# A change to a kernel

A Trainium2 kernel in Tile for eight cores. Each change is traced through the code before it is run; then its result is given, and at the end why.

## The inputs

From the reference program:

~~~python
kernel_name = 'mk_vit_tower_d1_tok_img768_r4_74b49c'
~~~

The reference program's inputs, by name, type and shape, before any split over the cores:

~~~text
x: bfloat16 [64, 3, 224, 224]
L0_tok_w_proj: bfloat16 [768, 192]
L0_tok_b_proj: bfloat16 [192]
L0_tok_ln_gamma: bfloat16 [192]
L0_tok_ln_beta: bfloat16 [192]
L0_attn_w_qkv: bfloat16 [192, 576]
L0_attn_w_proj: bfloat16 [192, 192]
L0_attn_b_proj: bfloat16 [192]
L0_ffn_w1: bfloat16 [12, 192]
L0_ffn_w2: bfloat16 [3072, 12]
L0_ffn_w_mfc: bfloat16 [3072, 192]
L0_ffn_w_proj: bfloat16 [192, 3072]
~~~

## The kernel

This version passes the check below.

~~~python
from itertools import islice
import concourse.bass as bass
from concourse import mybir
from concourse.kernels.custom_comms.operand import get_peer_info
from concourse.libnrt import PhysicalAddress, logical_to_physical_core_id
F32 = mybir.dt.float32
BF = mybir.dt.bfloat16
HF = mybir.dt.float16
I16 = mybir.dt.int16
U32 = mybir.dt.uint32
A = mybir.AluOpType
AF = mybir.ActivationFunctionType
AX = mybir.AxisListType
PSUM = bass.MemoryType.PSUM
NG = 2
NB = 4
TT = 7
GT = TT * 128
E = 192
NF = 24
NJ = 6
EPS = 1e-5
NTOK = 196.0
KTOP = 768.0
ITERS = 5
TH = 7
TP = 0
def input_shard_spec():
    return {"x": (("core_a", "core_b", "hbm"), None, None, None)}
def kernel(tc, ins, outs):
    nc = tc.nc
    out = outs[0]
    x = ins["x"]
    V, S, G, P = nc.vector, nc.scalar, nc.gpsimd, nc.tensor
    with (
        tc.sbuf_pool(name="const", bufs=1) as cp,
        tc.sbuf_pool(name="grp", bufs=2) as gp,
        tc.sbuf_pool(name="wrk", bufs=3) as wp,
        tc.psum_pool(name="acc", bufs=2) as pa,
        tc.psum_pool(name="rot", bufs=4) as ps,
        tc.psum_pool(name="sel", bufs=1) as pk,
        tc.tile_pool(name="dram", bufs=1, space=bass.MemoryType.DRAM) as dp,
    ):
        cnt = [0]
        def small(dt=F32):
            cnt[0] += 1
            return ps.tile([128, 512 if dt == F32 else 1024], dt, tag="rot", name=f"sm{cnt[0]}")
        def side(dt=F32):
            cnt[0] += 1
            return pa.tile([128, 512 if dt == F32 else 1024], dt, tag="acc", name=f"sd{cnt[0]}")
        def tiny(dt=F32, g=0):
            cnt[0] += 1
            return pk.tile([128, 512 if dt == F32 else 1024], dt, tag=f"sel{g}", name=f"tn{cnt[0]}")
        table = dp.tile([3072, 2 * E], BF, name="table")
        XR = cp.tile([128, 3 * 10752], BF, name="XR")
        X = XR[0:112, 0:10752].rearrange("p (c f) -> p c f", c=3)
        Xp = XR[0:112, 10752:21504].rearrange("p (c w f) -> p c w f", c=3, w=14)
        pT = XR[:, 21504:32256].rearrange("p (k t b j) -> p k t b j", k=6, t=TT, b=8)
        wpj = [XR[:, i * 3072:(i + 1) * 3072].rearrange("p (n t) -> p t n", t=NF) for i in range(2)]
        mT = XR[:, 21504:27648].rearrange("p (t k n) -> p t k n", t=NF, k=2)
        wm = XR[:, 27648:32256].rearrange("p (t e) -> p t e", t=NF)
        wtok = cp.tile([128, 6, E], BF, name="wtok")
        gam = cp.tile([128, E], BF, name="gam")
        bet = cp.tile([128, E], BF, name="bet")
        btok = cp.tile([128, E], BF, name="btok")
        bprj = cp.tile([128, E], BF, name="bprj")
        wqkv = cp.tile([128, 2, 576], BF, name="wqkv")
        wpA = cp.tile([128, E], BF, name="wpA")
        wpB = cp.tile([128, E], BF, name="wpB")
        w1n = cp.tile([12, E], BF, name="w1n")
        w2n = cp.tile([128, 288], BF, name="w2n")
        ids = []
        for dt, nm_ in ((BF, "idb"), (HF, "idh"), (F32, "idf")):
            t = cp.tile([128, 128], dt, name=nm_)
            G.memset(t[:], 0.0)
            G.affine_select(out=t[:], in_=t[:], compare_op=A.not_equal, fill=1.0, base=0,
                            pattern=[[-1, 128]], channel_multiplier=1)
            ids.append(t)
        idb, idh, idf = ids
        epst = cp.tile([128, 1], F32, name="epst")
        V.memset(epst[:], EPS)
        scr = cp.tile([128, 1], F32, name="scr")
        S.activation(out=scr[:], in_=epst[:], func=AF.Sqrt)
        for c in range(3):
            for hf in range(2):
                eng = nc.scalar if hf else nc.sync
                eng.dma_start(out=X[hf * 56:(hf + 1) * 56, c, :],
                              in_=x[hf * 4:hf * 4 + 4, c, :, :].rearrange("b (p y) w -> b p (y w)", y=16))
        warm = cp.tile([128, 512], BF, name="warm")
        V.memset(warm[:], 0.0)
        wps = pa.tile([128, 512], F32, tag="acc", name="wps")
        for i in range(15):
            P.matmul(wps[:], lhsT=warm[:, 0:128], rhs=warm[:], start=True, stop=True)
        G.memset(btok[:], 0.0)
        G.memset(bprj[:], 0.0)
        G.memset(wqkv[0:64, 1, :], 0.0)
        nc.scalar.dma_start(out=wtok[:], in_=ins["L0_tok_w_proj"][:].rearrange("(k p) e -> p k e", p=128))
        nc.sync.dma_start(out=btok[0:1, :], in_=ins["L0_tok_b_proj"][:].unsqueeze(0))
        nc.sync.dma_start(out=gam[:], in_=ins["L0_tok_ln_gamma"][:].partition_broadcast(128))
        nc.sync.dma_start(out=bet[:], in_=ins["L0_tok_ln_beta"][:].partition_broadcast(128))
        nc.sync.dma_start(out=wqkv[:, 0, :], in_=ins["L0_attn_w_qkv"][0:128, :])
        nc.sync.dma_start(out=wqkv[64:128, 1, :], in_=ins["L0_attn_w_qkv"][128:192, :])
        nc.sync.dma_start(out=wpA[:], in_=ins["L0_attn_w_proj"][0:128, :])
        for hh in range(2):
            nc.sync.dma_start(out=wpB[hh * 64:(hh + 1) * 64, :], in_=ins["L0_attn_w_proj"][128:192, :])
        nc.sync.dma_start(out=bprj[0:1, :], in_=ins["L0_attn_b_proj"][:].unsqueeze(0))
        nc.sync.dma_start(out=w1n[:], in_=ins["L0_ffn_w1"][:, :])
        nc.sync.dma_start(out=w2n[:], in_=ins["L0_ffn_w2"][:].rearrange("(n t) j -> n (t j)", t=NF))
        nc.sync.dma_start(out=table[:, 0:E], in_=ins["L0_ffn_w_mfc"][:, :])
        G.memset(pT[:, :, :, :, 28:32].rearrange("p k t b j -> p (k t b) j"), 0.0)
        ones = cp.tile([128, 128], BF, name="ones")
        G.memset(ones[:], 0.0)
        G.memset(ones[0:1, :], 1.0)
        ohf = cp.tile([128, NB], F32, name="ohf")
        G.memset(ohf[:], 1.0)
        G.affine_select(out=ohf[:], in_=ohf[:], compare_op=A.is_ge, fill=0.0, base=0,
                        pattern=[[-32, NB]], channel_multiplier=1)
        G.affine_select(out=ohf[:], in_=ohf[:], compare_op=A.is_ge, fill=0.0, base=27,
                        pattern=[[32, NB]], channel_multiplier=-1)
        oh = cp.tile([128, NB], HF, name="oh")
        V.tensor_copy(oh[:], ohf[:])
        xTs, yAs, yBs, sxs, pls = [], [], [], [], []
        for g in range(NG):
            t = cp.tile([128, 2, GT], HF, name=f"xT{g}")
            G.memset(t[0:64, 1, :], 0.0)
            xTs.append(t)
            t = cp.tile([128, GT], BF, name=f"yA{g}")
            G.memset(t[:], 0.0)
            yAs.append(t)
            t = cp.tile([128, GT], BF, name=f"yB{g}")
            G.memset(t[:], 0.0)
            yBs.append(t)
            t = cp.tile([128, 2, NB], HF, name=f"sx{g}")
            G.memset(t[:], 0.0)
            sxs.append(t)
            t = cp.tile([128, 2, NB], F32, name=f"pl{g}")
            G.memset(t[:], 0.0)
            pls.append(t)
        wmts = []
        for i in range(4):
            t = cp.tile([128, 4, 128], BF, name=f"wmt{i}")
            wmts.append(t)
        w1T = cp.tile([128, 2, 8, 12], F32, name="w1T")
        G.memset(w1T[:], 0.0)
        w2b = cp.tile([96, 3, 128], F32, name="w2b")
        wpT = cp.tile([128, NF, E], BF, name="wpT")
        def prep_small():
            t = tiny(BF)
            P.transpose(out=t[:, 0:12], in_=w1n[:, 0:128], identity=idb[0:12, 0:12])
            P.transpose(out=t[:, 12:24], in_=w1n[:, 64:192], identity=idb[0:12, 0:12])
            V.tensor_copy(w1T[:, 0, :, :], t[:, 0:12].unsqueeze(1).broadcast_to([128, 8, 12]))
            V.tensor_copy(w1T[64:128, 1, :, :], t[64:128, 12:24].unsqueeze(1).broadcast_to([64, 8, 12]))
            t = tiny(BF)
            for q in range(3):
                P.transpose(out=t[0:96, q * 128:(q + 1) * 128], in_=w2n[:, q * 96:(q + 1) * 96], identity=idb[:])
            S.copy(w2b[:], t[0:96, 0:384].rearrange("p (q n) -> p q n", q=3))
            t = tiny()
            for c0, rhs in ((0, None), (128, all1[:, 0:4])):
                for u in range(NF):
                    w = w2n[:, u * 12:(u + 1) * 12]
                    r = w if rhs is None else rhs
                    P.matmul(t[0:12, c0:c0 + r.shape[-1]], lhsT=w, rhs=r, start=(u == 0), stop=(u == NF - 1))
            V.tensor_scalar(out=gram[:], in0=t[0:12, 0:12], scalar1=1.0 / 3072, scalar2=None, op0=A.mult)
            V.tensor_scalar(out=wsum[:], in0=t[0:12, 128:129], scalar1=1.0 / 3072, scalar2=None, op0=A.mult)
        def prep_wp():
            for i in range(6):
                t = side(BF)
                for u in range(4):
                    for k in range(2):
                        P.transpose(out=t[:, u * E + k * 64:u * E + k * 64 + 128], in_=wpj[k][:, 4 * i + u, :],
                                    identity=idb[:])
                S.copy(wpT[:, 4 * i:4 * i + 4, :], t[:, 0:768].rearrange("p (t e) -> p t e", t=4))
                if i % 3 == 2:
                    a, b = 4 * i - 8, 4 * i + 4
                    nc.sync.dma_start(out=table[:, E:2 * E].rearrange("(n t) e -> n t e", t=NF)[:, a:b, :],
                                      in_=wpT[:, a:b, :])
                yield
        def prep_mT():
            for i in range(6):
                t = side(BF)
                for u in range(4):
                    for k in range(2):
                        P.transpose(out=t[:, (2 * u + k) * 128:(2 * u + k + 1) * 128],
                                    in_=wm[:, 4 * i + u, k * 64:k * 64 + 128], identity=idb[:])
                eng = V.tensor_copy if i % 2 else S.copy
                eng(mT[:, 4 * i:4 * i + 4, :, :].rearrange("p t k n -> p (t k n)"), t[:])
                yield
        def rstd_of(mv, n, tag):
            sd = wp.tile([128, n], F32, tag=tag + "sd", name=tag + "sd")
            S.activation(out=sd[:], in_=mv[:, :, 1], func=AF.Sqrt, bias=epst[:])
            rs = wp.tile([128, n], F32, tag=tag + "rs", name=tag + "rs")
            V.reciprocal(rs[:], sd[:])
            nm = wp.tile([128, n], F32, tag=tag + "nm", name=tag + "nm")
            V.scalar_tensor_tensor(out=nm[:], in0=mv[:, :, 0], scalar=-1.0, in1=rs[:], op0=A.mult, op1=A.mult)
            return rs, nm
        def stats(src, mv, k):
            st = wp.tile([128, 6], F32, tag="bst", name="bst")
            V.bn_stats(out=st[:], in_=src)
            V.bn_aggr(out=mv[:, k, :], in_=st[:])
        def patches():
            for c in range(3):
                V.tensor_copy(Xp[:, c, :, :].rearrange("p w (y x) -> p w y x", x=16),
                              X[:, c, :].rearrange("p (y w x) -> p w y x", y=16, w=14))
                for h in range(2):
                    k = c * 2 + h
                    for w in range(2):
                        t = small(BF)
                        for t7 in range(TT):
                            P.transpose(out=t[:, t7 * 112:(t7 + 1) * 112],
                                        in_=Xp[:, c, w * 7 + t7, h * 128:(h + 1) * 128], identity=idb[0:112, 0:112])
                        eng = V.tensor_copy if (2 * k + w) % 3 == 0 else S.copy
                        eng(pT[:, k, :, :, w:28:2],
                            t[:, 0:784].rearrange("p (t b j) -> p t b j", t=TT, b=8))
                        wps = side()
                        P.matmul(wps[0:112, :], lhsT=idb[0:112, 0:112], rhs=X[:, c, 0:512], start=True, stop=True)
                        yield
        def tok(g, h, alloc):
            for u in range(4):
                tl = [t for t in (2 * u, 2 * u + 1) if t < TT]
                n = len(tl)
                z = alloc()
                for i, t in enumerate(tl):
                    zo = z[:, i * E:(i + 1) * E]
                    for k in range(6):
                        P.matmul(zo, lhsT=pT[:, k, t, 4 * g:4 * g + 4, :].rearrange("p b j -> p (b j)"),
                                 rhs=wtok[:, k, :], start=(k == 0), stop=False)
                    P.matmul(zo, lhsT=ones[:], rhs=btok[:], start=False, stop=True)
                mv = wp.tile([128, n, 2], F32, tag=f"mvz{n}", name="mvz")
                for i in range(n):
                    stats(z[:, i * E:(i + 1) * E], mv, i)
                rs, nm = rstd_of(mv, n, f"z{n}")
                hu = h[:, 2 * u:2 * u + n, :]
                for i in range(n):
                    S.activation(out=h[:, 2 * u + i, :], in_=z[:, i * E:(i + 1) * E], func=AF.Identity,
                                 scale=rs[:, i:i + 1], bias=nm[:, i:i + 1])
                eng = G if g else V
                eng.tensor_tensor(out=hu, in0=hu, in1=gam[:].unsqueeze(1).broadcast_to([128, n, E]), op=A.mult)
                eng.tensor_tensor(out=hu, in0=hu, in1=bet[:].unsqueeze(1).broadcast_to([128, n, E]), op=A.add)
                yield
        def norm_T(g, src, xn, xT, alloc):
            for t0, n in ((0, 4), (4, 3)):
                mv = wp.tile([128, n, 2], F32, tag=f"mvn{n}", name="mvn")
                for i in range(n):
                    stats(src[:, t0 + i, :], mv, i)
                rs, nm = rstd_of(mv, n, f"n{n}")
                tp = alloc(HF)
                for i in range(n):
                    if i % 2:
                        S.activation(out=xn[:, t0 + i, :], in_=src[:, t0 + i, :], func=AF.Identity,
                                     scale=rs[:, i:i + 1], bias=nm[:, i:i + 1])
                    else:
                        V.tensor_scalar(out=xn[:, t0 + i, :], in0=src[:, t0 + i, :], scalar1=rs[:, i:i + 1],
                                        scalar2=nm[:, i:i + 1], op0=A.mult, op1=A.add)
                    P.transpose(out=tp[:, i * 128:(i + 1) * 128], in_=xn[:, t0 + i, 0:128], identity=idh[:])
                    P.transpose(out=tp[:, 512 + i * 128:512 + (i + 1) * 128], in_=xn[:, t0 + i, 64:192],
                                identity=idh[:])
                c0, c1 = t0 * 128, (t0 + n) * 128
                S.copy(xT[:, 0, c0:c1], tp[:, 0:n * 128])
                (S.copy if g else V.tensor_copy)(xT[64:128, 1, c0:c1], tp[64:128, 512:512 + n * 128])
                yield
        def toks(xT, kb, b0, nb):
            return xT[:, kb, :].rearrange("p (t b j) -> p t b j", t=TT, b=NB)[:, :, b0:b0 + nb, 0:28]
        def sums(xn, dst, sc, alloc):
            sp = alloc()
            for b, (c0, c1) in enumerate(((0, 128), (64, 192))):
                for t in range(TT):
                    P.matmul(sp[0:c1 - c0, b * NB:(b + 1) * NB], lhsT=xn[:, t, c0:c1], rhs=oh[:],
                             start=(t == 0), stop=(t == TT - 1))
            V.tensor_scalar(out=dst[:, 0, :], in0=sp[:, 0:NB], scalar1=sc, scalar2=None, op0=A.mult)
            V.tensor_scalar(out=dst[64:128, 1, :], in0=sp[64:128, NB:2 * NB], scalar1=sc, scalar2=None, op0=A.mult)
        def attn(g, h, h2, xn, xT):
            def asums():
                sx = sxs[g]
                sums(xn, sx, 1.0, small)
                sqk = small()
                for qk in range(2):
                    for kb in range(2):
                        P.matmul(sqk[:, qk * 6:qk * 6 + 4], lhsT=wqkv[:, kb, qk * E:qk * E + 128], rhs=sx[:, kb, :],
                                 start=(kb == 0), stop=(kb == 1))
                for qk in range(2):
                    for pr in range(2):
                        for kb in range(2):
                            P.matmul(sqk[pr * 64:(pr + 1) * 64, qk * 6 + 4:qk * 6 + 6],
                                     lhsT=wqkv[:, kb, qk * E + 128:(qk + 1) * E], rhs=sx[:, kb, 2 * pr:2 * pr + 2],
                                     start=(kb == 0), stop=(kb == 1))
                ssum = wp.tile([128, 2, 6], F32, tag="ssum", name="ssum")
                V.tensor_copy(ssum[:], sqk[:, 0:12].rearrange("p (a i) -> p a i", a=2))
                ssp = wp.tile([128, 6], F32, tag="ssp", name="ssp")
                V.tensor_tensor(out=ssp[:], in0=ssum[:, 0, :], in1=ssum[:, 1, :], op=A.mult)
                return ssp
            def im(ap, i):
                return ap.rearrange("p (t b j) -> p t b j", t=TT, b=2)[:, :, i, :]
            def mm(pr):
                cnt[0] += 1
                qkv = [small() for _ in range(3)]
                for m in (1, 0, 2):
                    for kb in range(2):
                        if pr < 2:
                            P.matmul(qkv[m][:, 0:392], lhsT=wqkv[:, kb, m * E:m * E + 128], rhs=toks(xT, kb, 2 * pr, 2),
                                     start=(kb == 0), stop=(kb == 1))
                        else:
                            for p2 in range(2):
                                P.matmul(qkv[m][p2 * 64:(p2 + 1) * 64, 0:392], lhsT=wqkv[:, kb, m * E + 128:(m + 1) * E],
                                         rhs=toks(xT, kb, 2 * p2, 2), start=(kb == 0), stop=(kb == 1))
                return [t[:, 0:392] for t in qkv]
            def ew1(pr, q, k, v):
                base = 2 * pr
                k2 = wp.tile([128, 392], BF, tag="k2", name="k2")
                jk = wp.tile([128, 392], BF, tag="jk", name="jk")
                for i in range(2):
                    S.activation(out=im(k2[:], i), in_=im(k, i), func=AF.Square,
                                 accum_out=ssq[:, 1, base + i:base + i + 1])
                for i in range(2):
                    S.activation(out=im(jk[:], i), in_=im(q, i), func=AF.Square,
                                 accum_out=ssq[:, 0, base + i:base + i + 1])
                y1 = wp.tile([128, 392], BF, tag="y1", name="y1")
                V.tensor_tensor(out=y1[:], in0=q, in1=k2[:], op=A.mult)
                return y1
            def ew2(pr, v, y1):
                base = 2 * pr
                sl = slice(base, base + 2)
                pp = wp.tile([128, 2, 2], F32, tag="pp", name="pp")
                S.activation(out=pp[:], in_=ssq[:, :, sl], func=AF.Sqrt)
                t1 = wp.tile([128, 2], F32, tag="t1", name="t1")
                V.scalar_tensor_tensor(out=t1[:], in0=pp[:, 0, :], scalar=NTOK, in1=pp[:, 1, :], op0=A.mult, op1=A.mult)
                V.tensor_tensor(out=t1[:], in0=t1[:], in1=ssp[:, sl], op=A.add)
                V.tensor_tensor(out=t1[:], in0=t1[:], in1=pp[:, 1, :], op=A.mult)
                sc = wp.tile([128, 2], F32, tag="sc", name="sc")
                V.reciprocal(sc[:], t1[:])
                vs = wp.tile([128, 392], BF, tag="vs", name="vs")
                for i in range(2):
                    S.activation(out=im(vs[:], i), in_=im(v, i), func=AF.Copy, scale=sc[:, i:i + 1])
                v4 = vs[:].rearrange("p (t b j) -> p t b j", t=TT, b=2)
                y4 = y1[:].rearrange("p (t b j) -> p t b j", t=TT, b=2)
                for p2 in range(2):
                    if pr < 2 and p2:
                        continue
                    r = slice(0, 128) if pr < 2 else slice(p2 * 64, (p2 + 1) * 64)
                    b0 = 2 * pr if pr < 2 else 2 * p2
                    dst = (yA if pr < 2 else yB)[r, :].rearrange("p (t b j) -> p t b j", t=TT, b=NB)
                    V.tensor_tensor(out=dst[:, :, b0:b0 + 2, 0:28], in0=v4[r], in1=y4[r], op=A.mult)
            yA, yB = yAs[g], yBs[g]
            ssq = wp.tile([128, 2, 6], F32, tag="ssq", name="ssq")
            a0 = mm(0)
            yield
            y0 = ew1(0, *a0)
            yield
            a1 = mm(1)
            yield
            ssp = asums()
            yield
            y1_ = ew1(1, *a1)
            yield
            ew2(0, a0[2], y0)
            yield
            a2 = mm(2)
            yield
            ew2(1, a1[2], y1_)
            yield
            y2_ = ew1(2, *a2)
            yield
            ew2(2, a2[2], y2_)
            yield
            for u in range(4):
                tl = [t for t in (2 * u, 2 * u + 1) if t < TT]
                n = len(tl)
                z = small()
                for i, t in enumerate(tl):
                    zo = z[:, i * E:(i + 1) * E]
                    P.matmul(zo, lhsT=yA[:, t * 128:(t + 1) * 128], rhs=wpA[:], start=True, stop=False)
                    P.matmul(zo, lhsT=yB[:, t * 128:(t + 1) * 128], rhs=wpB[:], start=False, stop=False)
                    if u % 2:
                        P.matmul(zo, lhsT=idh[:], rhs=h[:, t, :], start=False, stop=False)
                    P.matmul(zo, lhsT=ones[:], rhs=bprj[:], start=False, stop=True)
                zv = z[:, 0:n * E].rearrange("p (t e) -> p t e", t=n)
                if u % 2:
                    S.copy(h2[:, 2 * u:2 * u + n, :], zv)
                else:
                    V.tensor_tensor(out=h2[:, 2 * u:2 * u + n, :], in0=zv, in1=h[:, 2 * u:2 * u + n, :], op=A.add)
                yield
        def topk(g, xn, idxl, NI, mkf):
            pl = pls[g]
            sums(xn, pl, 1.0 / NTOK, lambda: tiny(g=g))
            yield
            rp = tiny(g=g)
            for b in range(2):
                P.matmul(rp[0:96, 0:NB], lhsT=w1T[:, b, :, :].rearrange("p c j -> p (c j)"), rhs=pl[:, b, :],
                         start=(b == 0), stop=(b == 1))
            rl = wp.tile([96, 8, NB], F32, tag=f"rl{g}", name="rl", bufs=2)
            V.scalar_tensor_tensor(out=rl[:], in0=rp[0:96, 0:NB].unsqueeze(1).broadcast_to([96, 8, NB]), scalar=0.0,
                                   in1=kmask[:], op0=A.max, op1=A.mult)
            r12 = rl[0:12, 0, :]
            yield
            cps = tiny(g=g)
            def logits(q):
                P.matmul(cps[:, q * 32:(q + 1) * 32], lhsT=w2b[:, q, :], rhs=rl[:].rearrange("p c b -> p (c b)"),
                         start=True, stop=True)
            mo = side()
            P.matmul(mo[0:12, 0:NB], lhsT=gram[:], rhs=r12, start=True, stop=True)
            logits(0)
            ur = wp.tile([12, 2, NB], F32, tag=f"ur{g}", name="ur", bufs=2)
            V.tensor_scalar(out=ur[:, 0, :], in0=r12, scalar1=wsum[:], scalar2=None, op0=A.mult)
            V.tensor_tensor(out=ur[:, 1, :], in0=mo[0:12, 0:NB], in1=r12, op=A.mult)
            m2 = side()
            P.matmul(m2[:, 0:2 * NB], lhsT=all1f[:], rhs=ur[:].rearrange("p a b -> p (a b)"), start=True, stop=True)
            logits(1)
            logits(2)
            mu = wp.tile([128, NB], F32, tag=f"mu{g}", name="mu", bufs=2)
            V.tensor_copy(mu[:], m2[:, 0:NB])
            mq = wp.tile([128, NB], F32, tag=f"mq{g}", name="mq", bufs=2)
            V.tensor_tensor(out=mq[:], in0=mu[:], in1=mu[:], op=A.mult)
            vr = wp.tile([128, NB], F32, tag=f"vr{g}", name="vr", bufs=2)
            V.scalar_tensor_tensor(out=vr[:], in0=m2[:, NB:2 * NB], scalar=1.00001, in1=mq[:], op0=A.mult, op1=A.subtract)
            sd = wp.tile([128, NB], F32, tag=f"tsd{g}", name="tsd", bufs=2)
            S.activation(out=sd[:], in_=vr[:], func=AF.Sqrt, bias=tiny_eps[:])
            ck = wp.tile([128, 96], F32, tag=f"ck{g}", name="ck", bufs=1)
            V.tensor_tensor(out=ck[:], in0=cps[:, 0:96], in1=tbi[:], op=A.add)
            yield
            def each(ap, n):
                return ap.unsqueeze(1).broadcast_to([128, n, NB])
            th = wp.tile([128, TH, NB], F32, tag=f"th{g}", name="th", bufs=2)
            V.tensor_tensor(out=th[:], in0=ckm[:], in1=each(sd[:], TH), op=A.mult)
            V.tensor_tensor(out=th[:], in0=th[:], in1=each(mu[:], TH), op=A.add)
            lo = wp.tile([128, NB], F32, tag=f"lo{g}", name="lo", bufs=2)
            ks = wp.tile([128, ITERS, TH, NB], F32, tag=f"ks{g}", name="ks", bufs=1)
            c3 = ck[:].rearrange("p (t b) -> p t b", b=NB)
            for it in range(ITERS):
                last = it == ITERS - 1
                ge = wp.tile([128, TH, NF, NB], BF, tag=f"ge{g}", name="ge", bufs=1)
                for eng, k0, k1 in ((G, 0, TP), (V, TP, TH)):
                    if k1 > k0:
                        eng.tensor_tensor(out=ge[:, k0:k1, :, :], in0=c3.unsqueeze(1).broadcast_to([128, k1 - k0, NF, NB]),
                                          in1=th[:, k0:k1, :].unsqueeze(2).broadcast_to([128, k1 - k0, NF, NB]), op=A.is_ge)
                if it == 0:
                    V.scalar_tensor_tensor(out=lo[:], in0=sd[:], scalar=-0.5777, in1=mu[:], op0=A.mult, op1=A.add)
                    V.tensor_tensor(out=ks[:].rearrange("p i k b -> p (i k) b"),
                                    in0=cks[:].rearrange("p i k b -> p (i k) b"), in1=each(sd[:], ITERS * TH), op=A.mult)
                cs = tiny(g=g)
                for t in range(NF):
                    P.matmul(cs[:, 0:TH * NB], lhsT=all1[:], rhs=ge[:, :, t, :], start=(t == 0), stop=(t == NF - 1))
                if last:
                    base = wp.tile([128, NB], F32, tag=f"lob{g}", name="lob", bufs=2)
                    V.scalar_tensor_tensor(out=base[:], in0=sd[:], scalar=-1e-6, in1=lo[:], op0=A.mult, op1=A.add)
                else:
                    bs = wp.tile([128, TH, NB], F32, tag=f"bs{g}", name="bs", bufs=2)
                    V.tensor_tensor(out=bs[:], in0=ks[:, it + 1, :, :], in1=each(lo[:], TH), op=A.add)
                yield
                gm = wp.tile([128, TH, NB], F32, tag=f"gm{g}", name="gm", bufs=2)
                V.scalar_tensor_tensor(out=gm[:], in0=cs[:, 0:TH * NB].rearrange("p (k b) -> p k b", b=NB), scalar=KTOP - 0.5,
                                       in1=each(ks[:, it, 0, :], TH), op0=A.is_ge, op1=A.mult)
                up = wp.tile([128, NB], F32, tag=f"up{g}", name="up", bufs=2)
                V.tensor_reduce(out=up[:], in_=gm[:].rearrange("p k b -> p b k"), axis=AX.X, op=A.add)
                lo2 = wp.tile([128, NB], F32, tag=f"lo{g}", name="lo", bufs=2)
                if not last:
                    th = wp.tile([128, TH, NB], F32, tag=f"th{g}", name="th", bufs=2)
                    V.tensor_tensor(out=th[:], in0=bs[:], in1=each(up[:], TH), op=A.add)
                    V.tensor_tensor(out=lo2[:], in0=lo[:], in1=up[:], op=A.add)
                else:
                    V.tensor_tensor(out=lo2[:], in0=base[:], in1=up[:], op=A.add)
                lo = lo2
            mkT = wp.tile([128, 96], BF, tag=f"mkT{g}", name="mkT", bufs=1)
            m3 = mkT[:].rearrange("p (t b) -> p t b", b=NB)
            V.tensor_tensor(out=m3, in0=c3, in1=each(lo[:], NF), op=A.is_ge)
            tp = tiny(BF, g=g)
            P.transpose(out=tp[0:96, 0:128], in_=mkT[:], identity=idb[:])
            rc = wp.tile([128, NB], BF, tag=f"rc{g}", name="rc", bufs=2)
            with nc.allow_low_precision(reason="integers up to 24 are exact in bf16"):
                V.tensor_reduce(out=rc[:], in_=mkT[:].rearrange("p (t b) -> p b t", b=NB), axis=AX.X, op=A.add)
            mk = wp.tile([96, 128], BF, tag=f"mk{g}", name="mk", bufs=1)
            V.tensor_copy(mk[:], tp[0:96, 0:128])
            mp = tiny(g=g)
            rk = mp[:, 0:96]
            P.matmul(rk, lhsT=lst[:], rhs=rc[:].unsqueeze(1).broadcast_to([128, NF, NB]), start=True, stop=False)
            P.matmul(rk, lhsT=mk[:], rhs=tri[:], start=False, stop=True)
            yield
            if mkf is not None:
                V.scalar_tensor_tensor(out=mkf[:], in0=rk, scalar=KTOP - 0.5, in1=mkT[:], op0=A.is_lt, op1=A.mult)
            p1 = wp.tile([128, NF, NI], I16, tag=f"p1{NI}", name="p1", bufs=1)
            V.scalar_tensor_tensor(out=p1[:], in0=rk.rearrange("p (t b) -> p t b", b=NB)[:, :, 0:NI], scalar=32.0,
                                   in1=mkT[:].rearrange("p (t b) -> p t b", b=NB)[:, :, 0:NI], op0=A.add, op1=A.mult)
            ai = wp.tile([128, NF * NI, 2], I16, tag=f"ai{NI}", name="ai", bufs=1)
            V.tensor_scalar(out=ai[:], in0=p1[:].rearrange("p t b -> p (t b)").unsqueeze(2).broadcast_to([128, NF * NI, 2]),
                            scalar1=31, scalar2=None, op0=A.bitwise_and)
            bi = wp.tile([128, NF, NI], I16, tag=f"bi{NI}", name="bi", bufs=1)
            V.tensor_scalar(out=bi[:], in0=p1[:], scalar1=5, scalar2=None, op0=A.logical_shift_right)
            lp = tiny(g=g)
            H = NF // 2
            for hf in range(2):
                Boh = wp.tile([128, H, 24, NI], HF, tag=f"Boh{hf}{NI}", name="Boh", bufs=1)
                Aoh = wp.tile([128, H * NI, 32], HF, tag=f"Aoh{hf}{NI}", name="Aoh", bufs=1)
                V.tensor_tensor(out=Boh[:], in0=bi[:, hf * H:(hf + 1) * H, :].unsqueeze(2).broadcast_to([128, H, 24, NI]),
                                in1=ioB[:, :, 0:NI].unsqueeze(1).broadcast_to([128, H, 24, NI]), op=A.is_equal)
                V.tensor_tensor(out=Boh[:], in0=Boh[:],
                                in1=fid[:, hf * H:(hf + 1) * H, 0:NI].unsqueeze(2).broadcast_to([128, H, 24, NI]), op=A.mult)
                V.tensor_tensor(out=Aoh[:].rearrange("p i (a d) -> p i a d", d=2),
                                in0=ai[:, hf * H * NI:(hf + 1) * H * NI, :].unsqueeze(2).broadcast_to([128, H * NI, 16, 2]),
                                in1=ioA[:].rearrange("p (a d) -> p a d", d=2).unsqueeze(1).broadcast_to([128, H * NI, 16, 2]),
                                op=A.is_equal)
                for t in range(H):
                    P.matmul(lp[0:32 * NI, 0:24 * NI], lhsT=Aoh[:, NI * t:NI * t + NI, :].rearrange("p i a -> p (i a)"),
                             rhs=Boh[:, t, :, :].rearrange("p b i -> p (b i)"), start=(hf == 0 and t == 0),
                             stop=(hf == 1 and t == H - 1))
            yield
            lv = lp[:, 0:24 * NI].rearrange("p (q j i) -> p q j i", q=4, j=NJ)
            for i in range(NI):
                for q in range(4):
                    src = lv[i * 32:(i + 1) * 32, q, :, i]
                    dst = idxl[q * 32:(q + 1) * 32, i, :]
                    V.tensor_scalar(out=dst, in0=src, scalar1=1536.0, scalar2=None, op0=A.add)
            yield
        def gather(idxl, imgs):
            n = len(imgs)
            for j in range(NJ):
                gt = gp.tile([128, n, 2 * E], BF, tag=f"G{n}", name="G", bufs=14 if n == 2 else NJ)
                for i, b in enumerate(imgs):
                    G.indirect_dma_start(out=gt[:, i, :], out_offset=None, in_=table[:, :],
                                         in_offset=bass.IndirectOffsetOnAxis(ap=idxl[:, b, j:j + 1], axis=0))
                yield gt
        def place(imgs):
            if len(imgs) == 2:
                return [(c, c % 2, 4 * (c // 2) + u, u // 2, u % 2) for u in range(4) for c in range(4)
                        if 4 * (c // 2) + u < TT]
            return [(c, 0, 2 * c + u, 0, u) for u in range(2) for c in range(4) if 2 * c + u < TT]
        def ffn_init(imgs, h2, acc=None):
            if acc is None:
                acc = [pa.tile([128, 512], F32, tag="acc", name=f"acc{k}") for k in range(len(imgs))]
            for c, i, t7, k, u in place(imgs):
                P.matmul(acc[k][c * 32:(c + 1) * 32, u * E:(u + 1) * E], lhsT=idh[:, imgs[i] * 32:(imgs[i] + 1) * 32],
                         rhs=h2[:, t7, :], start=(u == 0), stop=False, skip_group_check=True, tile_position=(0, c * 32))
            return acc
        def ffn_proj(imgs, acc, hid, ws, last):
            for c, i, t7, k, u in place(imgs):
                P.matmul(acc[k][c * 32:c * 32 + 28, u * E:(u + 1) * E], lhsT=hid[:, i, t7 * 28:(t7 + 1) * 28], rhs=ws[i],
                         start=False, stop=last, skip_group_check=True, tile_position=(0, c * 32))
        def ffn_out(imgs, acc, O):
            if len(imgs) == 1:
                V.tensor_copy(O[:, 0:E], acc[0][:, 0:E])
                S.copy(O[0:96, E:2 * E], acc[0][0:96, E:2 * E])
            else:
                V.tensor_copy(O[:, 0:2 * E], acc[0][:, 0:2 * E])
                S.copy(O[0:64, 2 * E:4 * E], acc[1][0:64, 0:2 * E])
                S.copy(O[64:128, 2 * E:3 * E], acc[1][64:128, 0:E])
        def sparse_steps(base, imgs, h2, xT, gts, O, done):
            n = len(imgs)
            cell = {}
            def T(j):
                gt = gts[j]
                wmt = wmts[(base + j) % 4]
                t = small(BF)
                for k in range(2):
                    for i in range(n):
                        P.transpose(out=t[:, (n * k + i) * 128:(n * k + i + 1) * 128], in_=gt[:, i, 64 * k:64 * k + 128],
                                    identity=idb[:])
                V.tensor_copy(wmt[:, 0:2 * n, :].rearrange("p k f -> p (k f)"), t[:, 0:n * 256])
            def M(j):
                wmt = wmts[(base + j) % 4]
                hid = cell[j] = wp.tile([128, n, 196], BF, tag=f"hid{n}", name="hid", bufs=5)
                f = small()
                for i in range(n):
                    for kb in range(2):
                        P.matmul(f[:, i * 196:(i + 1) * 196], lhsT=wmt[:, n * kb + i, :],
                                 rhs=toks(xT, kb, imgs[i], 1)[:, :, 0, :], start=(kb == 0), stop=(kb == 1))
                S.activation(out=hid[:].rearrange("p i n -> p (i n)"), in_=f[:, 0:n * 196], func=AF.Relu)
            def R(j):
                if j == 0:
                    cell["acc"] = ffn_init(imgs, h2)
                ffn_proj(imgs, cell["acc"], cell[j], [gts[j][:, i, E:2 * E] for i in range(n)], j == NJ - 1)
                if j == NJ - 1:
                    ffn_out(imgs, cell["acc"], O)
                    done()
            return [(T, M, R, j) for j in range(NJ)]
        def dense_pre(b, xT, hu):
            for t in range(0, NF, 2):
                f = small()
                for u in range(2):
                    for kb in range(2):
                        P.matmul(f[:, u * 196:(u + 1) * 196], lhsT=mT[:, t + u, kb, :], rhs=toks(xT, kb, b, 1)[:, :, 0, :],
                                 start=(kb == 0), stop=(kb == 1))
                S.activation(out=hu[t][0][:, hu[t][1]:hu[t][1] + 2, :], in_=f[:, 0:392].rearrange("p (t n) -> p t n", t=2), func=AF.Relu)
                yield
        def dense_steps(b, h2, hu, mkf, O, bank, done):
            cell = {}
            mk = mkf[:].rearrange("p (t b) -> p t b", b=NB)
            def M(t):
                hid = cell[t] = wp.tile([128, 2, 196], BF, tag="hidd", name="hid", bufs=5)
                for u in range(2):
                    src = hu[t + u][0][:, hu[t + u][1], :]
                    if u:
                        S.activation(out=hid[:, u, :], in_=src, func=AF.Copy, scale=mk[:, t + u, b:b + 1])
                    else:
                        V.tensor_scalar(out=hid[:, u, :], in0=src, scalar1=mk[:, t + u, b:b + 1], scalar2=None, op0=A.mult)
            def R(t):
                if t == 0:
                    cell["acc"] = ffn_init([b], h2, [tiny(g=bank)])
                for u in range(2):
                    ffn_proj([b], cell["acc"], cell[t][:, u:u + 1, :], [wpT[:, t + u, :]], t + u == NF - 1)
                if t == NF - 2:
                    ffn_out([b], cell["acc"], O)
                    done()
            return [(M, R, None, t) for t in range(0, NF, 2)]
        def staged(steps, lags):
            n = (len(steps) + 1) // 2
            for k in range(n + lags[-1]):
                for stage, lag in enumerate(lags):
                    if 0 <= k - lag < n:
                        for i in range(2 * (k - lag), min(2 * (k - lag) + 2, len(steps))):
                            steps[i][stage](steps[i][3])
                    yield
        def urgent(ge):
            while True:
                with tc.high_priority():
                    try:
                        next(ge)
                    except StopIteration:
                        return
                yield
        def merge(gens, plan):
            for c in plan:
                next(gens[c], None)
            for ge in gens.values():
                for _ in ge:
                    pass
        def run(*gens):
            gens = list(gens)
            while gens:
                for ge in list(gens):
                    try:
                        next(ge)
                    except StopIteration:
                        gens.remove(ge)
        recv = XR[0:112, 0:7 * NG * TT * E].rearrange("p (r g f) -> p r g f", r=7, g=NG)
        ov = out[:, :, :].rearrange("(r g i) (q t) e -> (i q) r g (t e)", g=NG, i=NB, t=TT)
        UNITS = (((0, 1), (2, 3)), ((2,), (3,), (0, 1)))
        PLAN = "kppkppkppppccfkpppkpppkpppkssspkppksssppppppkkgddddsssddddsssddddddsssddddddsssddddddsss"
        DENSE = ((1, (2,)), (1, (3,)))
        st = []
        for g in range(NG):
            d = dict(h=gp.tile([128, TT, E], HF, tag="h", name="h"), h2=gp.tile([128, TT, E], HF, tag="h2", name="h2"),
                     xn=gp.tile([128, TT, E], HF, tag="xn", name="xn"), xm=gp.tile([128, TT, E], HF, tag="xm", name="xm"),
                     idxl=gp.tile([128, NB, NJ], U32, tag="idxl", name="idxl"),
                     O={u: gp.tile([128, 2 * len(u) * E], BF, tag=f"O{u[0]}", name="O") for u in UNITS[g]})
            st.append(d)
        def front1(g, alloc):
            d = st[g]
            yield from tok(g, d["h"], alloc)
            yield from norm_T(g, d["h"], d["xn"], xTs[g], alloc)
        def front2(g):
            d = st[g]
            yield from attn(g, d["h"], d["h2"], d["xn"], xTs[g])
            yield from norm_T(g, d["h2"], d["xm"], xTs[g], small)
        def phys(arm, r):
            lg = arm.logical - arm.logical % 8 + r
            return PhysicalAddress.from_phys(logical_to_physical_core_id(lg, arm.node_id_4), node_id=arm.node_id_4)
        def pieces(unit):
            n = len(unit)
            w = 2 * n * E
            return [(b, (c * n + i) * 32, c * w, min(w, TT * E - c * w)) for i, b in enumerate(unit) for c in range(4 // n)]
        def deliver(cc, k, g, units, first):
            imgs = sorted(b for u in units for b in u)
            i0, i1 = imgs[0], imgs[-1] + 1
            for arm in tc.SwitchCoreId([mybir.EngineType.Pool, mybir.EngineType.SP], n=512):
                rank = arm.logical % 8
                if rank == 0:
                    if first:
                        cc.wait_entry_barrier(synchronizes=[recv])
                    for u in units:
                        for b, p0, c0, w in pieces(u):
                            nc.sync.dma_start(out=ov[b * 28:(b + 1) * 28, 0, g, c0:c0 + w], in_=st[g]["O"][u][p0:p0 + 28, 0:w])
                    np_ = sum(len(pieces(u)) for u in units)
                    tot = np_ * sum(bin(get_peer_info(phys(arm, r), arm.pa).peer_dma_mask).count("1") for r in range(1, 8))
                    cc.wait_inc(cc.sems[k], tot, acquire=[recv[i0 * 28:i1 * 28, :, g, :]])
                    nc.sync.dma_start(out=ov[i0 * 28:i1 * 28, 1:8, g, :], in_=recv[i0 * 28:i1 * 28, :, g, :])
                else:
                    dst = phys(arm, 0)
                    pi = get_peer_info(arm.pa, dst)
                    for u in units:
                        for b, p0, c0, w in pieces(u):
                            cc.remote_dma(recv[b * 28:(b + 1) * 28, rank - 1, g, c0:c0 + w], st[g]["O"][u][p0:p0 + 28, 0:w],
                                          remote_sem=cc.sems[k], pid=dst.pnc, routing_id=dst.rid,
                                          dma_engine_mask=pi.peer_dma_mask)
        run(patches())
        run(front1(0, small))
        def later(n, ge):
            for _ in range(n):
                yield
            yield from ge
        run(front2(0), later(2, front1(1, side)))
        pb4 = cp.tile([96, NB], F32, name="pb4")
        V.tensor_reduce(out=pb4[:], in_=idf[0:96, 0:96].rearrange("p (t b) -> p b t", b=NB), axis=AX.X, op=A.add)
        bones = cp.tile([96, 24, NB], BF, name="bones")
        G.tensor_copy(bones[:], pb4[:].unsqueeze(1).broadcast_to([96, 24, NB]))
        tri = cp.tile([96, 96], BF, name="tri")
        G.affine_select(out=tri[:], in_=bones[:].rearrange("p t b -> p (t b)"), compare_op=A.is_gt, fill=0.0, base=0,
                        pattern=[[1, 96]], channel_multiplier=-1)
        lst = cp.tile([128, 128], BF, name="lst")
        G.memset(lst[:], 1.0)
        G.affine_select(out=lst[:], in_=lst[:], compare_op=A.is_gt, fill=0.0, base=0,
                        pattern=[[1, 128]], channel_multiplier=-1)
        pc8 = cp.tile([96, 8], F32, name="pc8")
        V.tensor_reduce(out=pc8[:], in_=idf[0:96, 0:96].rearrange("p (c j) -> p c j", j=12), axis=AX.X, op=A.add)
        kmask = cp.tile([96, 8, NB], F32, name="kmask")
        G.tensor_copy(kmask[:], pc8[:].unsqueeze(2).broadcast_to([96, 8, NB]))
        io7 = cp.tile([128, TH, NB], F32, name="io7")
        G.iota(io7[:], pattern=[[1, TH], [0, NB]], base=1, channel_multiplier=0, allow_small_or_imprecise_dtypes=True)
        cks = cp.tile([128, ITERS, TH, NB], F32, name="cks")
        for it in range(ITERS):
            G.tensor_scalar(out=cks[:, it, :, :], in0=io7[:], scalar1=2.3105 / (TH + 1) ** (it + 1), scalar2=None, op0=A.mult)
        ckm = cp.tile([128, TH, NB], F32, name="ckm")
        G.tensor_scalar(out=ckm[:], in0=cks[:, 0, :, :], scalar1=-0.5777, scalar2=None, op0=A.add)
        tiny_eps = cp.tile([128, 1], F32, name="tiny_eps")
        G.memset(tiny_eps[:], 1e-36)
        tbi = cp.tile([128, 96], F32, name="tbi")
        G.iota(tbi[:], pattern=[[1, 96]], base=0, channel_multiplier=96, allow_small_or_imprecise_dtypes=True)
        G.tensor_scalar(out=tbi[:], in0=tbi[:], scalar1=-1e-25, scalar2=None, op0=A.mult)
        all1 = cp.tile([128, 128], BF, name="all1")
        G.memset(all1[:], 1.0)
        all1f = cp.tile([12, 128], F32, name="all1f")
        G.memset(all1f[:], 1.0)
        gram = cp.tile([12, 12], F32, name="gram")
        wsum = cp.tile([12, 1], F32, name="wsum")
        ioA = cp.tile([128, 32], I16, name="ioA")
        G.iota(ioA[:], pattern=[[1, 32]], base=0, channel_multiplier=0)
        ioB = cp.tile([128, 24, NB], I16, name="ioB")
        G.iota(ioB[:], pattern=[[1, 24], [0, NB]], base=1, channel_multiplier=0)
        fid = cp.tile([128, NF, NB], HF, name="fid")
        fidf = cp.tile([128, NF, NB], F32, name="fidf")
        G.iota(fidf[:], pattern=[[1, NF], [0, NB]], base=-1536, channel_multiplier=NF, allow_small_or_imprecise_dtypes=True)
        G.tensor_copy(fid[:], fidf[:])
        prep_small()
        for k in range(2):
            nc.sync.dma_start(out=XR[:, k * 3072:(k + 1) * 3072], in_=ins["L0_ffn_w_proj"][64 * k:64 * k + 128, :])
        nc.sync.dma_start(out=wm[:, :, :], in_=ins["L0_ffn_w_mfc"][:, :].rearrange("(n t) e -> n t e", t=NF))
        mkf = [None, cp.tile([128, 96], F32, name="mkf")]
        top0 = topk(0, st[0]["xm"], st[0]["idxl"], 4, mkf[0])
        run(islice(urgent(top0), 9), front2(1))
        run(prep_wp())
        run(prep_mT())
        hux = cp.tile([128, 14, 196], BF, name="hux")
        hud = [XR[:, 18816:18816 + 12 * 196].rearrange("p (t n) -> p t n", n=196),
               XR[:, 27648:27648 + 22 * 196].rearrange("p (t n) -> p t n", n=196)]
        hus = {}
        for (g, u), hd, n, x0 in zip(DENSE, hud, (12, 22), (0, 12)):
            hus[g, u] = [(hd, t) if t < n else (hux, t - n + x0) for t in range(NF)]
        with tc.collective(replica_groups=[list(range(8))], shared_outs=[recv], sems=6) as cc:
            sparse = [(g, u) for g in range(NG) for u in UNITS[g] if (g, u) not in DENSE]
            gts = {}
            made = [0]
            def fin(g, u):
                k = made[0]
                made[0] += 1
                deliver(cc, k, g, (u,), k == 0)
            def steps_of(g, u, bank=0):
                O = st[g]["O"][u]
                done = lambda: fin(g, u)
                if (g, u) in DENSE:
                    return dense_steps(u[0], st[g]["h2"], hus[g, u], mkf[g], O, bank, done)
                return sparse_steps(sparse.index((g, u)) * NJ, u, st[g]["h2"], xTs[g], gts.setdefault((g, u), []), O, done)
            def fetch(group):
                for g, u in sparse:
                    if g == group:
                        gts.setdefault((g, u), []).extend(gather(st[g]["idxl"], u))
                return
                yield
            gens = {
                "k": urgent(topk(1, st[1]["xm"], st[1]["idxl"], 2, mkf[1])),
                "p": (None for g, u in DENSE for _ in dense_pre(u[0], xTs[g], hus[g, u])),
                "c": top0,
                "f": fetch(0),
                "g": fetch(1),
                "s": staged([x for g, u in sparse for x in steps_of(g, u)], (0, 1, 2)),
                "d": staged([x for n, (g, u) in enumerate(DENSE) for x in steps_of(g, u, n)], (0, 1)),
            }
            with tc.manual_schedule(engines={mybir.EngineType.PE}):
                merge(gens, PLAN)
~~~

## The check

Each version is built for the chip and then run in the instruction-level simulator with its race detector on. The run must end, and the outputs must be finite and agree with the reference within bounds. A version can fail by a data race, a semaphore race, a deadlock, NaN or inf, wrong values, a read of memory that it has not written, or a refusal by the build. The simulator fills memory that was never written with NaN and refuses most reads of bytes that still belong to an earlier tile. Tile gives a tile its slot at its first write; tiles of one tag take their slots in the order in which the code first writes them, while other ready work may be reordered; a deadlock over slots is found when the kernel is built.

## Change 1, to the kernel above

~~~diff
--- before.py
+++ after.py
@@ -24,7 +24,7 @@
 KTOP = 768.0
 ITERS = 5
 TH = 7
-TP = 0
+TP = (2, 0)
 def input_shard_spec():
     return {"x": (("core_a", "core_b", "hbm"), None, None, None)}
 def kernel(tc, ins, outs):
@@ -182,8 +182,7 @@
                     for k in range(2):
                         P.transpose(out=t[:, (2 * u + k) * 128:(2 * u + k + 1) * 128],
                                     in_=wm[:, 4 * i + u, k * 64:k * 64 + 128], identity=idb[:])
-                eng = V.tensor_copy if i % 2 else S.copy
-                eng(mT[:, 4 * i:4 * i + 4, :, :].rearrange("p t k n -> p (t k n)"), t[:])
+                S.copy(mT[:, 4 * i:4 * i + 4, :, :].rearrange("p t k n -> p (t k n)"), t[:])
                 yield
         def rstd_of(mv, n, tag):
             sd = wp.tile([128, n], F32, tag=tag + "sd", name=tag + "sd")
@@ -427,7 +426,7 @@
             for it in range(ITERS):
                 last = it == ITERS - 1
                 ge = wp.tile([128, TH, NF, NB], BF, tag=f"ge{g}", name="ge", bufs=1)
-                for eng, k0, k1 in ((G, 0, TP), (V, TP, TH)):
+                for eng, k0, k1 in ((G, 0, TP[g]), (V, TP[g], TH)):
                     if k1 > k0:
                         eng.tensor_tensor(out=ge[:, k0:k1, :, :], in0=c3.unsqueeze(1).broadcast_to([128, k1 - k0, NF, NB]),
                                           in1=th[:, k0:k1, :].unsqueeze(2).broadcast_to([128, k1 - k0, NF, NB]), op=A.is_ge)
@@ -631,7 +630,7 @@
         recv = XR[0:112, 0:7 * NG * TT * E].rearrange("p (r g f) -> p r g f", r=7, g=NG)
         ov = out[:, :, :].rearrange("(r g i) (q t) e -> (i q) r g (t e)", g=NG, i=NB, t=TT)
         UNITS = (((0, 1), (2, 3)), ((2,), (3,), (0, 1)))
-        PLAN = "kppkppkppppccfkpppkpppkpppkssspkppksssppppppkkgddddsssddddsssddddddsssddddddsssddddddsss"
+        PLAN = "kpkpkppcCfppkppppkppppkppppksssppkssskpppppkkgsssddddsssddddsssddddddsssddddddsssddddddsss"
         DENSE = ((1, (2,)), (1, (3,)))
         st = []
         for g in range(NG):
@@ -765,6 +764,7 @@
                 "k": urgent(topk(1, st[1]["xm"], st[1]["idxl"], 2, mkf[1])),
                 "p": (None for g, u in DENSE for _ in dense_pre(u[0], xTs[g], hus[g, u])),
                 "c": top0,
+                "C": urgent(top0),
                 "f": fetch(0),
                 "g": fetch(1),
                 "s": staged([x for g, u in sparse for x in steps_of(g, u)], (0, 1, 2)),
~~~

### Trace

1. Hunks, in order.
 - `TP = (2, 0)`: a pair in place of 0; no memory.
 - `prep_mT`: all six PSUM "acc" tiles are evacuated into `mT` by `S.copy`.
 - `TP[g]`: for g=0, GpSimd writes `ge[:, 0:2]` and VectorE `ge[:, 2:7]` (tag ge0, bufs=1).
 - `PLAN`: new trace order of k, p, c, C, f, g, s, d.
 - `"C": urgent(top0)`: a second driver of the same generator.

2. Is any use of `TP` still scalar? The only use is the loop header, inside `topk(g, ...)`, where g is 0 or 1. For g=0 the ranges are (0,2) and (2,7), covering 7; for g=1, (0,0) is skipped by `if k1 > k0` and V takes (0,7). Every byte of `ge` is written before the 24 matmuls read `ge[:, :, t, :]`.

3. Is the GpSimd operation legal? `c3` views `ck`, `th` and `ge` are all SBUF tiles from `wp`; PSUM, forbidden to GpSimd in the Trainium skill's GPSIMD page, is not touched. Shapes are [128,2,24,4] for output and both broadcasts. Inputs are fp32, output 0/1 in bf16, exact. The Trainium skill does not list compare operators for this engine's elementwise instruction; that leaves a small doubt about acceptance.

4. Is the new pair of writers ordered? `ge` has one slot; trip 1's G and V writes both need trip 0's matmuls finished, a tracked tile release. The two writes hit disjoint k. G reads `th[:, 0:2]`, written by V, a cross-engine dependency Tile waits on. `th` has two slots; each new `th` follows `cs`, which follows the G write. Trip 4 writes no new `th`. On the G queue no later operation is needed by these compares, so no cycle appears.

5. `S.copy` for odd i: t is [128,1024] bf16 PSUM, output is SBUF `mT[:, 4i:4i+4]`, 4·2·128=1024. ScalarE may read PSUM in any dtype, and i=0,2,4 already have this form. Closed.

6. Do c and C advance top0 correctly? `topk` yields: sums 1, `rl` 2, `ck` 3, iterations 4 to 8, rank 9, `lp` 10, `idxl` 11. `islice(urgent(top0), 9)` leaves it at yield 9; the discarded `urgent` calls `next(ge)` rather than delegating, so its closing does not close top0. Then c reaches 10 and C reaches 11, writing all four images of `idxl` under high priority, before f. At the final drain c ends top0 and C catches `StopIteration`. The indices exist before the gathers.

7. k count: 3 before cC, then 4, 5, 6, 7, 8 (after the first sss), 9 (after the second), 10, 11 directly before g. `mkf` is written in resume 10 and `idxl` of group 1 in resume 11. Both precede g and every d. p count is 4, 6, 10, 14, 18, 20, 25; `dense_pre` has 12·2=24 yields, and `next(gens[c], None)` absorbs the extra. All `hus` are written before d.

8. s: 18 steps give n=9 and 11 groups of three yields. Two groups run before g, touching T(0..3) and M(0,1), all from group 0's tiles. Group 7 is the first to need group 1's `gts`, and is after g. The plan gives 8 groups; three drain.

9. Can the gathers lock? Tag G2 has 14 slots; f takes 12, g six more, so four wait on R(0) to R(3). R(0), R(1) are in group 3, now right after g; R(2), R(3) in group 4. Their predecessors on PE need only group 0 gathers and V/S evacuations. `deliver` comes later. No cycle.

10. PSUM slots: `mo` and `m2` take "acc" at k3, before s; unit 0 takes both slots at group 3 and frees them at group 5, before unit 1 at group 6. Dense bank 0 uses sel0 after top0's `lp` was read in C; bank 1 uses sel1 after k11. d count is 4+4+6+6+6=26 = 13·2. `hid` tags hold four tiles at most between M and R against five slots.

11. Delivery order: unit 0 now ends at group 5, with d at 8; dense 0 ends at d14. So `made` gives semaphore 0 to sparse unit 0 and 1 to dense 0, reversed from before. Every core traces the same order, each delivery has its own `cc.sems[k]`, five of six, and `first` still follows k==0. `tot` uses the same unit's `pieces` on both sides. `recv` ends at column 18816, where `hud[0]` begins, so no overlap.

12. No step found a fault. The riskiest new access is the GpSimd write of `ge[:, 0:2]`, closed by the disjoint `TP[g]` ranges and tile dependencies; the C handoff is closed by the count of 9+1+1 yields. The forecast is a pass, with residual doubt over the compare's acceptance on GpSimd and scheduling.

Verdict before the run: it passes the check (chance of passing: 87 in 100).

### Result

The version was refused by the build.

~~~text
AssertionError: tensor_tensor on nc.gpsimd: is_ge with in0 dt.float32, in1 dt.float32 and out dt.bfloat16 has no Pool-engine datapath: with a floating-point out the Pool engine runs only pow, or add, subtract and mult on floating-point inputs (neuron-cc: NCC_IBIR766 "the Pool engine only supports pow/add/subtract/mult for float TensorTensor", or NCC_IXCG966 / NCC_IXCG083 when in0 is a 32- or 64-bit integer); use nc.vector.tensor_tensor
~~~

## Trying a fix

The message refuses a `tensor_tensor` on `nc.gpsimd` with op `is_ge`, float32 inputs and bfloat16 output: with a floating-point output the Pool engine runs only pow, add, subtract and mult. The probe compare in `topk` is that instruction: `c3` and `th` are F32 and `ge` is BF. While `TP = 0`, the range (0, 0) failed `if k1 > k0`, so `G` never issued it. `TP = (2, 0)` gives `G` the range (0, 2) for group 0. Step 3 named this as a doubt, not as a fault. A repair has to give `G` a supported operation and still leave 0 or 1 in `ge[:, 0:2]`. Subtracting on `G`, then testing the sign on `V` in place, keeps the split and needs no new tile. Setting `TP` back to zero would undo it. No other printed `G` elementwise call compares.

~~~diff
--- before.py
+++ after.py
@@ -430,5 +430,9 @@
                     if k1 > k0:
                         eng.tensor_tensor(out=ge[:, k0:k1, :, :], in0=c3.unsqueeze(1).broadcast_to([128, k1 - k0, NF, NB]),
-                                          in1=th[:, k0:k1, :].unsqueeze(2).broadcast_to([128, k1 - k0, NF, NB]), op=A.is_ge)
+                                          in1=th[:, k0:k1, :].unsqueeze(2).broadcast_to([128, k1 - k0, NF, NB]),
+                                          op=A.subtract if eng is G else A.is_ge)
+                if TP[g]:
+                    V.tensor_scalar(out=ge[:, 0:TP[g], :, :], in0=ge[:, 0:TP[g], :, :], scalar1=0.0, scalar2=None,
+                                    op0=A.is_ge)
                 if it == 0:
                     V.scalar_tensor_tensor(out=lo[:], in0=sd[:], scalar=-0.5777, in1=mu[:], op0=A.mult, op1=A.add)
~~~

Pool now runs a float subtract, which the message permits. Rounding the difference to bfloat16 keeps its sign, and equality gives zero, so the test against 0.0 yields the old bits except for differences near underflow. The in-place `V` instruction reads and writes the same elements after `G`, before the 24 matmuls, and adds no memory. What remains is a fault in the new `PLAN` order or a slot deadlock that the refusal hid; the counts in steps 6 to 10 make that unlikely. Chance of passing: 84 in 100.

The patched version passed the check.

The run confirms that the build accepts the subtract on `G` and that outputs stay within bounds; the patched version was not run on a chip. The patch cures the fault, since Pool no longer compares. It gives up part of the offload: for group 0, `V` still handles `ge[:, 0:2]` in a second compare that waits for `G`. The new `PLAN` and the `S.copy` hunk passed together with the rest.

## Why change 1 failed

The deciding rule comes from the message: whether Pool accepts a `tensor_tensor` depends on the operator together with the input and output dtypes, so operands in SBUF and matching shapes are not enough.

Before the change `TP = 0` protected the line. The range given to `G` was empty for both groups, so the loop reached `eng.tensor_tensor` with `V` alone, and the entry for `G` was never built.

On a chip. The build refuses this version, so no program exists and nothing reaches a chip.

The trace in hindsight. Step 3 went wrong. It checked memory, shapes and the exactness of the 0/1 output, had no support for the operator itself, and still left only "a small doubt about acceptance". Step 12 repeated the doubt, yet named the ordering of the same write as the riskiest point.

The printed code gave a warning: the `tensor_tensor` calls that GpSimd really issues before the change, in `tok`, use `A.mult` and `A.add`. Its compares are `G.affine_select`, another instruction.

To carry over. When a change gives GpSimd an elementwise instruction that the passing kernel never issued there, check the operator together with input and output dtypes: a `tensor_tensor` compare with a floating-point output is refused on that engine. A range that was empty before the change is no evidence that its line builds.
